# A change to a kernel

A Trainium2 kernel in raw Bass. Each change is traced through the code before it is run; then its result is given, and at the end why.

## The inputs

From the reference program:

~~~python
kernel_name = 'mk_xattn_ffn_d1_seqx_r8_0d5e2b'
~~~

The reference program's inputs, by name, type and shape:

~~~text
x: float32 [4, 256, 256]
ctx_512: float32 [4, 256, 64]
L0_xattn_W_k: float32 [64, 64]
L0_xattn_b_k: float32 [64]
L0_xattn_ln_gamma: float32 [256]
L0_xattn_ln_beta: float32 [256]
L0_ffn_router_w: float32 [32, 256]
L0_ffn_router_b: float32 [32]
L0_ffn_gate_w: float32 [32, 192, 256]
L0_ffn_up_w: float32 [32, 192, 256]
L0_ffn_down_w: float32 [32, 256, 192]
L0_ffn_shared_gate_w: float32 [192, 256]
L0_ffn_shared_up_w: float32 [192, 256]
L0_ffn_shared_down_w: float32 [256, 192]
~~~

## The kernel

This version passes the check below. Parts that the changes do not touch are left out, as marked.

~~~python
from contextlib import ExitStack
import concourse.bass as bass
from concourse import mybir
F32 = mybir.dt.float32
BF16 = mybir.dt.bfloat16
I32 = mybir.dt.int32
U32 = mybir.dt.uint32
ALU = mybir.AluOpType
ACT = mybir.ActivationFunctionType
AX = mybir.AxisListType
P = 128
B, S, H = 4, 256, 256
D = 64
NE, TOPK, I = 32, 4, 192
ROUTED_SCALE = 1.8
T = B * S
NT = T // P
TB = S // P
HALF = NT // 2
RSQRT_BITS = 0x5F3759DF
HC = H // P
GU = 2 * I
ROUTES = T * TOPK
PAIRS = NE // 2
HALF_ROWS = 64
SPILL_PAIRS = 15
OFTEN = 4
SPILL_SLOTS = 64
TILES = NE + SPILL_SLOTS // 2
SLOTS = 8
RING = 8
LEAD = 3
GROUP = 4
SHARED = NE
LATE = 20
I0, I1 = 128, 64
LN_EPS, SIM_EPS = 1e-5, 1e-6
SIM_SCALE = float(H) ** -0.5
def build(nc, x, ctxT, wkT, bk, gamma, beta, routerT, router_b, w_gu, w_da, w_db, out):
    es = ExitStack()
    with es:
        def sb(name, shape, dt=F32):
            return es.enter_context(nc.sbuf_tensor(name, shape, dt))
        def pb(name):
            return es.enter_context(nc.psum_tensor(name, [P, 512], F32))
        def sem(name):
            return es.enter_context(nc.semaphore(name))
        rows_d = nc.dram_tensor("rows_d", [T, H], F32, kind="Internal").ap()
        y_d = nc.dram_tensor("y_d", [ROUTES + TILES * P, H], F32, kind="Internal").ap()
# ... lines 50 to 52 left out
        SCRATCH = (NE - LATE) * HC * GU
        at = [0]
        def scratch(parts, words, dt=F32):
            a = wgu[0:parts, LATE * HC * GU + at[0]:LATE * HC * GU + at[0] + words]
            at[0] += words
            assert at[0] <= SCRATCH
            return a if dt == F32 else a.bitcast(dt)
        ctxT_s = scratch(D + 1, T)
        wkT_s = scratch(D + 1, D)
        kvT = scratch(D, T)
        kv = scratch(P, NT * D)
        outT = scratch(D, T)
        gam = scratch(P, S)
        bet = scratch(P, S)
        z1 = scratch(P, 2 * S).rearrange("p (b s) -> p b s", b=2)
        z2 = scratch(P, NT * S).rearrange("p (k s) -> p k s", k=NT)
        logits = scratch(P, NT * NE).rearrange("p (k e) -> p k e", k=NT)
        stats = scratch(P, NT * 6).rearrange("p (k s) -> p k s", k=NT)
        mv_s = scratch(P, NT * 2).rearrange("p (k s) -> p k s", k=NT)
        rs_s = scratch(P, NT)
        newton = scratch(P, 3 * HALF).rearrange("p (v k) -> p v k", v=3)
        at[0] = 0
        NC = NT * TOPK
# ... lines 76 to 86 left out
        pre = scratch(P, 2 * (16 + NE)).rearrange("p (b e) -> p b e", b=2)
# ... lines 88 to 102 left out
        xres = sb("xres", [P, NT, H])
        xn = sb("xn", [P, NT, H])
        xnT = sb("xnT", [P, HC, T])
# ... lines 106 to 108 left out
        ident = sb("ident", [P, P])
# ... lines 110 to 116 left out
        mv = sb("mv", [P, NT, 2])
        rs = sb("rs", [P, NT])
        nmax = sb("nmax", [P, NT])
        esum = sb("esum", [P, NT])
        rsum = sb("rsum", [P, NT])
# ... lines 122 to 138 left out
        ps_x = [pb(f"ps_x{n}") for n in range(2)]
        ps_g = [pb(f"ps_g{n}") for n in range(2)]
        ps_h = [pb(f"ps_h{n}") for n in range(2)]
        ps_y = [pb(f"ps_y{n}") for n in range(2)]
        x_in = [sem(f"x_in{n}") for n in range(2)]
        ctx_in, affine_in, router_in = sem("ctx_in"), sem("affine_in"), sem("router_in")
# ... lines 145 to 147 left out
        dve_const, pool_const = sem("dve_const"), sem("pool_const")
        xn_ready = sem("xn_ready")
        xT_done, xT_copied = sem("xT_done"), sem("xT_copied")
        kvT_done, kv_done, kv_copied = sem("kvT_done"), sem("kv_done"), sem("kv_copied")
        oT_done, oT_copied = sem("oT_done"), sem("oT_copied")
        sim_done, sim_read, z_ready, exp_done = sem("sim_done"), sem("sim_read"), sem("z_ready"), sem("exp_done")
        x2_ready, logit_done, logit_copied = sem("x2_ready"), sem("logit_done"), sem("logit_copied")
        top_ready, wexp_done, rows_in = sem("top_ready"), sem("wexp_done"), sem("rows_in")
# ... lines 156 to 158 left out
        dve_step, pool_step = sem("dve_step"), sem("pool_step")
# ... lines 160 to 172 left out
        def w_down1(e):
            at = e % 2 * I1
            return wdb[at:at + I1, e // 2, :]
# ... lines 176 to 185 left out
        block = es.enter_context(nc.Block())
        @block.sync
        def _(sp):
            xv = x.rearrange("(k p) h -> p k h", p=P)
            sp.dma_start(xres[:, 0:4, :], xv[:, 0:4, :]).then_inc(x_in[0], 16)
            sp.dma_start(ctxT_s[0:D, :], ctxT).then_inc(ctx_in, 16)
            sp.dma_start(wkT_s[0:D, :], wkT).then_inc(ctx_in, 16)
            sp.dma_start(wkT_s[D:D + 1, :], bk).then_inc(ctx_in, 16)
            sp.dma_start(xres[:, 4:8, :], xv[:, 4:8, :]).then_inc(x_in[1], 16)
            sp.dma_start(gam, gamma.to_broadcast([P, S])).then_inc(affine_in, 16)
            sp.dma_start(bet, beta.to_broadcast([P, S])).then_inc(affine_in, 16)
            sp.dma_start(rt_w[:, :, :], routerT).then_inc(router_in, 16)
            sp.dma_start(rt_b[:, :], router_b).then_inc(router_in, 16)
            by_pair = w_db[:, 0:NE * H].rearrange("i (m t h) -> i m t h", t=2, h=H)
            def load_group(g):
                a, b, done = g * GROUP, (g + 1) * GROUP, w_group[g]
                sp.dma_start(wgu[:, a * HC * GU:b * HC * GU], w_gu[:, a * HC * GU:b * HC * GU]).then_inc(done, 16)
                sp.dma_start(wda[:, a * H:b * H], w_da[:, a * H:b * H]).then_inc(done, 16)
                for t in range(2):
                    sp.dma_start(wdb[t * I1:(t + 1) * I1, a // 2:b // 2, :], by_pair[:, a // 2:b // 2, t, :]).then_inc(done, 16)
            sp.dma_start(w_up_all(SHARED), w_gu[:, SHARED * HC * GU:(SHARED + 1) * HC * GU]).then_inc(w_shared, 16)
            sp.dma_start(w_down0(SHARED), w_da[:, SHARED * H:(SHARED + 1) * H]).then_inc(w_shared, 16)
            sp.dma_start(w_down1(SHARED), w_db[:, SHARED * H:(SHARED + 1) * H]).then_inc(w_shared, 16)
            for g in range(LATE // GROUP):
                load_group(g)
            rv = rows_d.rearrange("(k p) h -> p k h", p=P)
            for n in range(2):
                sp.wait_ge(x2_ready, 4 * n + 4)
                sp.dma_start(rv[:, 4 * n:4 * n + 4, :], xn[:, 4 * n:4 * n + 4, :]).then_inc(rows_in, 16)
# ... lines 215 to 249 left out
        def _(pool):
            g = nc.gpsimd
            g.memset(ident[:, :], 0.0).then_inc(pool_step, 1)
            g.memset(lower[:, :], 1.0).then_inc(pool_step, 1)
            g.memset(ones[:, :], 1.0)
            pool.wait_ge(pool_step, 2)
            g.affine_select(out=ident[:, :], in_=ident[:, :], compare_op=ALU.not_equal, fill=1.0,
                            base=0, pattern=[[-1, P]], channel_multiplier=1)
            g.affine_select(out=lower[:, :], in_=lower[:, :], compare_op=ALU.is_gt, fill=0.0,
                            base=0, pattern=[[1, P]], channel_multiplier=-1)
            g.iota(iota_f[:, :], pattern=[[1, P]], base=0, channel_multiplier=0, allow_small_or_imprecise_dtypes=True)
            g.iota(iota_b[:, :], pattern=[[1, P]], base=0, channel_multiplier=0, allow_small_or_imprecise_dtypes=True)
            g.iota(pcol[:, :], pattern=[[0, 1]], base=0, channel_multiplier=1, allow_small_or_imprecise_dtypes=True)
            g.iota(dummy[:, :], pattern=[[P, TILES]], base=ROUTES + P, channel_multiplier=1, allow_small_or_imprecise_dtypes=True)
            g.iota(idx[:, TILES:TILES + 2 * LEAD], pattern=[[0, 2 * LEAD]], base=0, channel_multiplier=1)
            g.iota(tile_no[:, :, :], pattern=[[TOPK, NT], [1, TOPK]], base=1, channel_multiplier=0,
                   allow_small_or_imprecise_dtypes=True).then_inc(pool_const, 1)
            pool.wait_ge(eqj_ready, 1)
            g.tensor_tensor(lists4[:, :, 1, :], eqj3, tile_no[:, :, :].rearrange("p k c -> p (k c)").unsqueeze(2)
                            .to_broadcast([P, NC, TILES]), ALU.mult).then_inc(tile_part, 1)
            def gather(j):
                g.indirect_dma_start(xg[j % RING], None, rows_d, bass.IndirectOffsetOnAxis(ap=idx[:, j:j + 1], axis=0)).then_inc(
                    gathered[j % RING], 16)
            def scatter(j):
                pool.wait_ge(r_y, j + 1)
                g.indirect_dma_start(y_d, bass.IndirectOffsetOnAxis(ap=to[:, j:j + 1], axis=0), y[:, j % 4, :], None).then_inc(
                    scattered[j % 4], 16)
            def pair(m):
                scatter(2 * m)
                scatter(2 * m + 1)
                gather(2 * (m + LEAD))
                gather(2 * (m + LEAD) + 1)
            pool.wait_ge(rows_in, 16 * 2)
            pool.wait_ge(idx_ready, 1)
            for j in range(2 * LEAD):
                gather(j)
            for m in range(PAIRS):
                pair(m)
            pool.wait_ge(spill_ready, 1)
            n_pairs = g.value_load(spills[0:1, 0:1], min_val=0, max_val=SPILL_PAIRS)
            def spill_pairs(first, end):
                for q in range(first, end):
                    with pool.If(n_pairs > q):
                        pair(PAIRS + q)
            spill_pairs(0, OFTEN)
            with pool.If(n_pairs > OFTEN):
                spill_pairs(OFTEN, SPILL_PAIRS)
        @block.scalar
        def _(act):
            a = nc.scalar
            for n in range(2):
                act.wait_ge(kvT_done, n + 1)
                a.activation(kvT[:, n * 512:(n + 1) * 512], ps_h[n][0:D, :], ACT.Copy).then_inc(kv_copied, 1)
            act.wait_ge(kv_done, 1)
            a.activation(kv, ps_y[0][:, :], ACT.Copy).then_inc(kv_copied, 1)
            def copy_xT(n):
                k = n % NT
                act.wait_ge(xT_done, n + 1)
                a.activation(xnT[:, :, k * P:(k + 1) * P], ps_x[n % 2][:, 0:HC * P].rearrange("p (c t) -> p c t", c=HC),
                             ACT.Copy).then_inc(xT_copied, 1)
            def copy_outT(b):
                act.wait_ge(oT_done, b + 1)
                a.activation(outT[:, b * S:(b + 1) * S], ps_y[(b + 1) % 2][0:D, 0:S], ACT.Copy,
                             scale=SIM_SCALE).then_inc(oT_copied, 1)
            for n in range(2):
                for k in range(n * HALF, (n + 1) * HALF):
                    copy_xT(k)
                for b in range(2 * n, 2 * n + 2):
                    copy_outT(b)
            for k in range(NT):
                act.wait_ge(z_ready, k + 1)
                a.activation(z2[:, k, :], z2[:, k, :], ACT.Exp, bias=nmax[:, k:k + 1],
                             accum_out=esum[:, k:k + 1]).then_inc(exp_done, 1)
            for k in range(NT + 1):
                if k < NT:
                    copy_xT(NT + k)
                if k >= 1:
                    act.wait_ge(logit_done, k)
                    a.activation(logits[:, k - 1, :], ps_h[(k - 1) % 2][:, 0:NE], ACT.Copy).then_inc(logit_copied, 1)
            act.wait_ge(top_ready, 1)
            a.activation(w4[:, :, :], w4[:, :, :], ACT.Exp).then_inc(wexp_done, 1)
            for s in range(NT):
                act.wait_ge(s_gu, s + 1)
                if s >= 2:
                    act.wait_ge(s_mul, s - 1)
# ... lines 335 to 369 left out
        def _(pe):
            t = nc.tensor
            pe.wait_ge(ctx_in, 48)
            pe.wait_ge(dve_const, 1)
            for n in range(2):
                t.matmul(ps_h[n][0:D, :], wkT_s, ctxT_s[:, n * 512:(n + 1) * 512], start=True, stop=True).then_inc(kvT_done, 1)
            for k in range(NT):
                last = t.matmul(ps_y[0][:, k * D:(k + 1) * D], ctxT_s[:, k * P:(k + 1) * P], wkT_s, start=True, stop=True)
            last.then_inc(kv_done, 1)
            def transpose_x(n):
                k = n % NT
                if n < NT:
                    pe.wait_ge(xn_ready, n + 1)
                else:
                    pe.wait_ge(x2_ready, k + 1)
                if n >= 2:
                    pe.wait_ge(xT_copied, n - 1)
                for c in range(HC):
                    last = t.transpose(ps_x[n % 2][:, c * P:(c + 1) * P], xn[:, k, c * P:(c + 1) * P], ident[:, :])
                last.then_inc(xT_done, 1)
            def attend(b):
                pe.wait_ge(xT_copied, 2 * b + 2)
                pe.wait_ge(kv_copied, 3)
                if b >= 2:
                    pe.wait_ge(oT_copied, b - 1)
                for c in range(TB):
                    k = TB * b + c
                    last = t.matmul(ps_y[(b + 1) % 2][0:D, 0:S], kv[:, k * D:(k + 1) * D], xnT[:, c, b * S:(b + 1) * S],
                                    start=(c == 0), stop=(c == TB - 1))
                last.then_inc(oT_done, 1)
            def sim_bank(k):
                return (ps_g, ps_y)[k // HALF][k % HALF // 2][:, k % 2 * S:(k % 2 + 1) * S]
            def similarity(k):
                b = k // TB
                pe.wait_ge(oT_copied, b + 1 if k < HALF else B)
                t.matmul(sim_bank(k), outT[:, k * P:(k + 1) * P], kvT[:, b * S:(b + 1) * S],
                         start=True, stop=True).then_inc(sim_done, 1)
            def route(k):
                pe.wait_ge(xT_copied, NT + k + 1)
                if k == 0:
                    pe.wait_ge(router_in, 32)
                if k >= 2:
                    pe.wait_ge(logit_copied, k - 1)
                for c in range(HC):
                    t.matmul(ps_h[k % 2][:, 0:NE], xnT[:, c, k * P:(k + 1) * P], rt_w[:, c, :], start=(c == 0), stop=False)
                t.matmul(ps_h[k % 2][:, 0:NE], ones_row[:, :], rt_b[:, :], start=False, stop=True).then_inc(logit_done, 1)
            pe.wait_ge(pool_const, 1)
            for k in range(HALF):
                transpose_x(k)
            for b in range(2):
                attend(b)
                similarity(2 * b)
                similarity(2 * b + 1)
            for k in range(HALF, NT):
                transpose_x(k)
            attend(2)
            attend(3)
            for k in range(HALF, NT):
                similarity(k)
            for k in range(NT + 1):
                if k < NT:
                    transpose_x(NT + k)
                if k >= 1:
                    route(k - 1)
            def shared_up(s):
                if s == 0:
                    pe.wait_ge(sim_read, NT)
# ... lines 437 to 447 left out
            def shared_down(s):
# ... lines 449 to 451 left out
                t.matmul(ps_y[s % 2][:, 0:H], shared_hT0[s % 2], w_down0(SHARED), start=True, stop=False)
                t.matmul(ps_y[s % 2][:, 0:H], shared_hT1[s % 2], w_down1(SHARED), start=False, stop=True).then_inc(s_dn, 1)
            def rank():
                pe.wait_ge(oh_ready, 1)
                pe.wait_ge(xT_copied, 2 * NT)
                for part, m in enumerate((lower, ones)):
                    for c in range(TOPK):
                        last = t.matmul(ps_x[0][:, part * NT * NE:(part + 1) * NT * NE], m[:, :], oh4[:, :, c, :],
                                        start=(c == 0), stop=(c == TOPK - 1))
                last.then_inc(rank_done, 1)
# ... lines 462 to 556 left out
        def _(dve):
            v = nc.vector
            steps = [0]
            def step_of(ins):
                steps[0] += 1
                ins.then_inc(dve_step, 1)
                return steps[0]
            def link(ins):
                dve.wait_ge(dve_step, step_of(ins))
            v.memset(ctxT_s[D:D + 1, :], 1.0).then_inc(dve_const, 1)
            v.memset(ones_row[:, :], 1.0)
            v.memset(pre[:, :, :], 0.0)
            def rsqrt(where, variance, eps):
                arg, y0, part = newton[:, 0, :], where, newton[:, 1, :]
                link(v.tensor_scalar(arg, variance, eps, None, ALU.add))
                link(v.tensor_scalar(newton[:, 2, :].bitcast(I32), arg.bitcast(I32), 1, None, ALU.arith_shift_right))
                link(v.tensor_scalar(y0.bitcast(I32), newton[:, 2, :].bitcast(I32), -1.0, float(RSQRT_BITS), ALU.mult, ALU.add))
                for n in range(3):
                    link(v.scalar_tensor_tensor(part, y0, -0.5, y0, ALU.mult, ALU.mult))
                    link(v.tensor_tensor(part, part, arg, ALU.mult))
                    last = v.scalar_tensor_tensor(y0, part, 1.5, y0, ALU.add, ALU.mult)
                    if n < 2:
                        link(last)
                return last
            def variances(m, n):
                return m[:, n * HALF:(n + 1) * HALF, 1:2].rearrange("p k o -> p (k o)")
            def normalise(k, done):
                v.tensor_scalar(xn[:, k, :], xres[:, k, :], mv[:, k, 0:1], rs[:, k:k + 1],
                                ALU.subtract, ALU.mult).then_inc(done, 1)
            for n in range(2):
                half = range(n * HALF, (n + 1) * HALF)
                dve.wait_ge(x_in[n], 16)
                for k in half:
                    last = v.bn_stats(stats[:, k, :], xres[:, k, :])
                link(last)
                for k in half:
                    last = v.bn_aggr(mv[:, k, :], stats[:, k, :])
                link(last)
                link(rsqrt(rs[:, n * HALF:(n + 1) * HALF], variances(mv, n), LN_EPS))
                for k in half:
                    normalise(k, xn_ready)
            dve.wait_ge(affine_in, 32)
            for n in range(2):
                half = range(n * HALF, (n + 1) * HALF)
                sim = {k: (ps_g, ps_y)[n][k % HALF // 2][:, k % 2 * S:(k % 2 + 1) * S] for k in half}
                for k in half:
                    dve.wait_ge(sim_done, k // 2 * 2 + 2)
                    last = v.bn_stats(stats[:, k, :], sim[k])
                link(last)
                for k in half:
                    last = v.bn_aggr(mv_s[:, k, :], stats[:, k, :])
                link(last)
                link(rsqrt(rs_s[:, n * HALF:(n + 1) * HALF], variances(mv_s, n), SIM_EPS))
                z2_step = {}
                for k in [*half, None]:
                    if k is not None:
                        if k - 2 in half:
                            dve.wait_ge(dve_step, z2_step[k - 2])
                        v.scalar_tensor_tensor(z1[:, k % 2, :], sim[k], mv_s[:, k, 0:1], gam, ALU.subtract, ALU.mult).then_inc(sim_read, 1)
                    before = (n + 1) * HALF - 1 if k is None else k - 1
                    if before in half:
                        dve.wait_ge(sim_read, before + 1)
                        z2_step[before] = step_of(v.scalar_tensor_tensor(
                            z2[:, before, :], z1[:, before % 2, :], rs_s[:, before:before + 1], bet, ALU.mult, ALU.add))
                    if before - 1 in half:
                        dve.wait_ge(dve_step, z2_step[before - 1])
                        v.tensor_reduce(nmax[:, before - 1:before], z2[:, before - 1, :], AX.X, ALU.max, negate=True).then_inc(z_ready, 1)
                dve.wait_ge(dve_step, z2_step[half[-1]])
                v.tensor_reduce(nmax[:, half[-1]:half[-1] + 1], z2[:, half[-1], :], AX.X, ALU.max, negate=True).then_inc(z_ready, 1)
            for n in range(2):
                half = range(n * HALF, (n + 1) * HALF)
                dve.wait_ge(exp_done, (n + 1) * HALF)
                link(v.reciprocal(rsum[:, half[0]:half[0] + HALF], esum[:, half[0]:half[0] + HALF]))
                dve.wait_ge(xn_ready, (n + 1) * HALF)
                for k in half:
                    last = v.scalar_tensor_tensor(xres[:, k, :], z2[:, k, :], rsum[:, k:k + 1], xres[:, k, :], ALU.mult, ALU.add)
                link(last)
                for k in half:
                    last = v.bn_stats(stats[:, k, :], xres[:, k, :])
                link(last)
                for k in half:
                    last = v.bn_aggr(mv[:, k, :], stats[:, k, :])
                link(last)
                link(rsqrt(rs[:, n * HALF:(n + 1) * HALF], variances(mv, n), LN_EPS))
                for k in half:
                    dve.wait_ge(xT_done, k + 1)
                    normalise(k, x2_ready)
            for k in range(NT):
                dve.wait_ge(logit_copied, k + 1)
                link(v.max(top[:, k, :], logits[:, k, :]))
                last = v.max_index(topi[:, k, :], top[:, k, :], logits[:, k, :])
# ... lines 648 to 671 left out
            shared_sum(1)
            dve.wait_ge(rank_done, 1)
            ranks = ps_x[0][:, 0:NT * NE].rearrange("p (k e) -> p k e", k=NT)
            totals = ps_x[0][:, NT * NE:2 * NT * NE].rearrange("p (k e) -> p k e", k=NT)
            link(v.memset(cum[:, 0, :], 0.0))
# ... lines 677 to 773 left out
def kernel(x, ctx_512, L0_xattn_W_k, L0_xattn_b_k, L0_xattn_ln_gamma, L0_xattn_ln_beta, L0_ffn_router_w,
# ... lines 775 to 779 left out
    def all_experts(routed, shared):
        return np.concatenate([np.asarray(routed), np.asarray(shared)[None]], axis=0)
# ... lines 782 to 784 left out
    arrays = {
        "x": np.asarray(x).reshape(T, H),
        "ctxT": np.asarray(ctx_512).transpose(2, 0, 1).reshape(D, T),
# ... lines 788 to 799 left out
    ins = [nc.dram_tensor(n, a.shape, mybir.dt.from_np(a.dtype), kind="ExternalInput").ap() for n, a in arrays.items()]
    out = nc.dram_tensor("out", (T, H), F32, kind="ExternalOutput").ap()
# ... lines 802 to 805 left out
~~~

## The check

Each version is built for the chip and then run in the instruction-level simulator with its race detector on. The run must end, and the outputs must be finite and agree with the reference within bounds. A version can fail by a data race, a semaphore race, a deadlock, NaN or inf, wrong values, a read of memory that it has not written, or a refusal by the build. The simulator fills memory that was never written with NaN and refuses most reads of bytes that still belong to an earlier tile. The race detector takes semaphore waits and drains, with what follows from them, as order. Queue order serves between TensorE's matmuls and transposes, except in the row-tile case below; on another engine it does not order a compute instruction's write after an earlier compute instruction's read, whatever the distance. It also counts as data races, when nothing orders them, two engines on one PSUM bank and 32-partition quadrant, reads included; two matmuls from different row tiles of one tiling mode into one bank and quadrant; and two Pool instructions in which different Q7 cores both read or both write the same 16 partitions, the cores being counted from each operand's start partition. A wait on an engine's compute instruction covers its earlier compute instructions. Most reads of SBUF or PSUM bytes last written under another tensor's name are refused, padding included.

## Change 1, to the kernel above

~~~diff
--- before.py
+++ after.py
@@ -36,7 +36,7 @@
 I0, I1 = 128, 64
 LN_EPS, SIM_EPS = 1e-5, 1e-6
 SIM_SCALE = float(H) ** -0.5
-def build(nc, x, ctxT, wkT, bk, gamma, beta, routerT, router_b, w_gu, w_da, w_db, out):
+def build(nc, x, xT, ctxT, wkT, bk, gamma, beta, routerT, router_b, w_gu, w_da, w_db, out):
     es = ExitStack()
     with es:
         def sb(name, shape, dt=F32):
@@ -59,18 +59,20 @@
             return a if dt == F32 else a.bitcast(dt)
         ctxT_s = scratch(D + 1, T)
         wkT_s = scratch(D + 1, D)
-        kvT = scratch(D, T)
+        kvT = scratch(D, B * 2 * S).rearrange("p (b g s) -> p b g s", b=B, g=2)
         kv = scratch(P, NT * D)
         outT = scratch(D, T)
-        gam = scratch(P, S)
+        gam = scratch(D, S)
         bet = scratch(P, S)
-        z1 = scratch(P, 2 * S).rearrange("p (b s) -> p b s", b=2)
+        squares = scratch(P, S)
         z2 = scratch(P, NT * S).rearrange("p (k s) -> p k s", k=NT)
         logits = scratch(P, NT * NE).rearrange("p (k e) -> p k e", k=NT)
         stats = scratch(P, NT * 6).rearrange("p (k s) -> p k s", k=NT)
-        mv_s = scratch(P, NT * 2).rearrange("p (k s) -> p k s", k=NT)
+        ctx_sum = scratch(D + 1, B)
+        sq_sum = scratch(P, NT)
+        eps_x = scratch(P, NT)
         rs_s = scratch(P, NT)
-        newton = scratch(P, 3 * HALF).rearrange("p (v k) -> p v k", v=3)
+        newton = scratch(P, 3 * NT).rearrange("p (v k) -> p v k", v=3)
         at[0] = 0
         NC = NT * TOPK
         oh = scratch(P, NC * NE // 2, BF16)
@@ -116,6 +118,7 @@
         tile_no = sb("tile_no", [P, NT, TOPK], BF16)
         mv = sb("mv", [P, NT, 2])
         rs = sb("rs", [P, NT])
+        shift = sb("shift", [P, NT])
         nmax = sb("nmax", [P, NT])
         esum = sb("esum", [P, NT])
         rsum = sb("rsum", [P, NT])
@@ -141,17 +144,18 @@
         ps_h = [pb(f"ps_h{n}") for n in range(2)]
         ps_y = [pb(f"ps_y{n}") for n in range(2)]
         x_in = [sem(f"x_in{n}") for n in range(2)]
+        xT_in = [sem(f"xT_in{n}") for n in range(2)]
         ctx_in, affine_in, router_in = sem("ctx_in"), sem("affine_in"), sem("router_in")
         w_shared = sem("w_shared")
         w_group = [sem(f"w_group{n}") for n in range(NE // GROUP)]
         w_slot = [sem(f"w_slot{n}") for n in range(SLOTS)]
         dve_const, pool_const = sem("dve_const"), sem("pool_const")
-        xn_ready = sem("xn_ready")
+        ctx_centred, kv_done, kv_copied, kvT_scaled = sem("ctx_centred"), sem("kv_done"), sem("kv_copied"), sem("kvT_scaled")
+        oT_done, oT_copied = sem("oT_done"), sem("oT_copied")
+        sim_done, sq_done, sim_read, z_ready, exp_done = sem("sim_done"), sem("sq_done"), sem("sim_read"), sem("z_ready"), sem("exp_done")
         xT_done, xT_copied = sem("xT_done"), sem("xT_copied")
-        kvT_done, kv_done, kv_copied = sem("kvT_done"), sem("kv_done"), sem("kv_copied")
-        oT_done, oT_copied = sem("oT_done"), sem("oT_copied")
-        sim_done, sim_read, z_ready, exp_done = sem("sim_done"), sem("sim_read"), sem("z_ready"), sem("exp_done")
-        x2_ready, logit_done, logit_copied = sem("x2_ready"), sem("logit_done"), sem("logit_copied")
+        x2_ready, x2_act, shift_ready = sem("x2_ready"), sem("x2_act"), sem("shift_ready")
+        logit_done, logit_copied = sem("logit_done"), sem("logit_copied")
         top_ready, wexp_done, rows_in = sem("top_ready"), sem("wexp_done"), sem("rows_in")
         oh_ready, rank_done = sem("oh_ready"), sem("rank_done")
         eqj_ready, tile_part, places_ready, idx_done = sem("eqj_ready"), sem("tile_part"), sem("places_ready"), sem("idx_done")
@@ -183,17 +187,28 @@
         h_rest = [h[:, 2 * I0:2 * I0 + I1], h[:, 2 * I0 + I1:2 * I]]
         hT_first = [hT[:, 0:P], hT[:, P:2 * P]]
         hT_rest = [hT[0:I1, 2 * P:3 * P], hT[I1:2 * I1, 2 * P:3 * P]]
+        def sim_bank(k):
+            return (ps_g, ps_y, ps_x, ps_h)[k // 2][k % 2]
+        def kvT_bank(b):
+            return sim_bank(HALF + b)[0:D, 0:S]
+        def kv_bank(b):
+            return sim_bank(HALF + b)[:, S:S + TB * D]
+        def oT_bank(b):
+            return sim_bank(HALF + b)[0:D, 0:S]
         block = es.enter_context(nc.Block())
         @block.sync
         def _(sp):
             xv = x.rearrange("(k p) h -> p k h", p=P)
-            sp.dma_start(xres[:, 0:4, :], xv[:, 0:4, :]).then_inc(x_in[0], 16)
             sp.dma_start(ctxT_s[0:D, :], ctxT).then_inc(ctx_in, 16)
             sp.dma_start(wkT_s[0:D, :], wkT).then_inc(ctx_in, 16)
             sp.dma_start(wkT_s[D:D + 1, :], bk).then_inc(ctx_in, 16)
+            for n in range(2):
+                sp.dma_start(xnT[:, :, n * 512:(n + 1) * 512], xT[:, :, n * 512:(n + 1) * 512]).then_inc(xT_in[n], 16)
+                if n == 0:
+                    sp.dma_start(gam, gamma.to_broadcast([D, S])).then_inc(affine_in, 16)
+                    sp.dma_start(xres[:, 0:4, :], xv[:, 0:4, :]).then_inc(x_in[0], 16)
+                    sp.dma_start(bet, beta.to_broadcast([P, S])).then_inc(affine_in, 16)
             sp.dma_start(xres[:, 4:8, :], xv[:, 4:8, :]).then_inc(x_in[1], 16)
-            sp.dma_start(gam, gamma.to_broadcast([P, S])).then_inc(affine_in, 16)
-            sp.dma_start(bet, beta.to_broadcast([P, S])).then_inc(affine_in, 16)
             sp.dma_start(rt_w[:, :, :], routerT).then_inc(router_in, 16)
             sp.dma_start(rt_b[:, :], router_b).then_inc(router_in, 16)
             by_pair = w_db[:, 0:NE * H].rearrange("i (m t h) -> i m t h", t=2, h=H)
@@ -209,9 +224,11 @@
             for g in range(LATE // GROUP):
                 load_group(g)
             rv = rows_d.rearrange("(k p) h -> p k h", p=P)
-            for n in range(2):
-                sp.wait_ge(x2_ready, 4 * n + 4)
-                sp.dma_start(rv[:, 4 * n:4 * n + 4, :], xn[:, 4 * n:4 * n + 4, :]).then_inc(rows_in, 16)
+            sp.wait_ge(x2_ready, 4)
+            sp.dma_start(rv[:, 0:4, :], xn[:, 0:4, :]).then_inc(rows_in, 16)
+            sp.wait_ge(x2_ready, 6)
+            sp.wait_ge(x2_act, 2)
+            sp.dma_start(rv[:, 4:8, :], xn[:, 4:8, :]).then_inc(rows_in, 16)
             sp.wait_ge(idx_done, 1)
             sp.wait_ge(spill_ready, 1)
             for g in range(LATE // GROUP, NE // GROUP):
@@ -264,6 +281,11 @@
             g.iota(idx[:, TILES:TILES + 2 * LEAD], pattern=[[0, 2 * LEAD]], base=0, channel_multiplier=1)
             g.iota(tile_no[:, :, :], pattern=[[TOPK, NT], [1, TOPK]], base=1, channel_multiplier=0,
                    allow_small_or_imprecise_dtypes=True).then_inc(pool_const, 1)
+            for b in range(B):
+                pool.wait_ge(kv_copied, 2 * b + 1)
+                if b == 0:
+                    pool.wait_ge(affine_in, 32)
+                g.tensor_tensor(kvT[:, b, 1, :], kvT[:, b, 0, :], gam, ALU.mult).then_inc(kvT_scaled, 1)
             pool.wait_ge(eqj_ready, 1)
             g.tensor_tensor(lists4[:, :, 1, :], eqj3, tile_no[:, :, :].rearrange("p k c -> p (k c)").unsqueeze(2)
                             .to_broadcast([P, NC, TILES]), ALU.mult).then_inc(tile_part, 1)
@@ -297,35 +319,54 @@
         @block.scalar
         def _(act):
             a = nc.scalar
-            for n in range(2):
-                act.wait_ge(kvT_done, n + 1)
-                a.activation(kvT[:, n * 512:(n + 1) * 512], ps_h[n][0:D, :], ACT.Copy).then_inc(kv_copied, 1)
-            act.wait_ge(kv_done, 1)
-            a.activation(kv, ps_y[0][:, :], ACT.Copy).then_inc(kv_copied, 1)
-            def copy_xT(n):
-                k = n % NT
-                act.wait_ge(xT_done, n + 1)
-                a.activation(xnT[:, :, k * P:(k + 1) * P], ps_x[n % 2][:, 0:HC * P].rearrange("p (c t) -> p c t", c=HC),
-                             ACT.Copy).then_inc(xT_copied, 1)
+            def copy_kv(b):
+                act.wait_ge(kv_done, b + 1)
+                a.activation(kvT[:, b, 0, :], kvT_bank(b), ACT.Copy, scale=1.0 / S).then_inc(kv_copied, 1)
+                a.activation(kv[:, b * TB * D:(b + 1) * TB * D], kv_bank(b), ACT.Copy, scale=1.0 / S).then_inc(kv_copied, 1)
             def copy_outT(b):
                 act.wait_ge(oT_done, b + 1)
-                a.activation(outT[:, b * S:(b + 1) * S], ps_y[(b + 1) % 2][0:D, 0:S], ACT.Copy,
-                             scale=SIM_SCALE).then_inc(oT_copied, 1)
-            for n in range(2):
-                for k in range(n * HALF, (n + 1) * HALF):
-                    copy_xT(k)
-                for b in range(2 * n, 2 * n + 2):
-                    copy_outT(b)
+                a.activation(outT[:, b * S:(b + 1) * S], oT_bank(b), ACT.Copy).then_inc(oT_copied, 1)
+            def square(k):
+                act.wait_ge(sim_done, k + 1)
+                if k >= 1:
+                    act.wait_ge(sq_done, k)
+                a.activation(squares, sim_bank(k)[:, 0:S], ACT.Square, accum_out=sq_sum[:, k:k + 1]).then_inc(sq_done, 1)
+            copy_kv(0)
+            copy_kv(1)
+            copy_outT(0)
+            copy_kv(2)
+            copy_outT(1)
+            square(0)
+            square(1)
+            copy_kv(3)
+            square(2)
+            copy_outT(2)
+            square(3)
+            copy_outT(3)
+            for k in range(HALF, NT):
+                square(k)
             for k in range(NT):
                 act.wait_ge(z_ready, k + 1)
                 a.activation(z2[:, k, :], z2[:, k, :], ACT.Exp, bias=nmax[:, k:k + 1],
                              accum_out=esum[:, k:k + 1]).then_inc(exp_done, 1)
+            def copy_xT(k):
+                act.wait_ge(xT_done, k + 1)
+                a.activation(xnT[:, :, k * P:(k + 1) * P], ps_x[k % 2][:, 0:HC * P].rearrange("p (c t) -> p c t", c=HC),
+                             ACT.Copy).then_inc(xT_copied, 1)
+            def copy_logits(k):
+                act.wait_ge(logit_done, k + 1)
+                a.activation(logits[:, k, :], ps_h[k % 2][:, 0:NE], ACT.Copy).then_inc(logit_copied, 1)
+            def normalise(k):
+                a.activation(xn[:, k, :], xres[:, k, :], ACT.Identity, bias=shift[:, k:k + 1], scale=rs[:, k:k + 1]).then_inc(x2_act, 1)
             for k in range(NT + 1):
+                if k == 4:
+                    act.wait_ge(shift_ready, 1)
+                    normalise(5)
+                    normalise(7)
                 if k < NT:
-                    copy_xT(NT + k)
+                    copy_xT(k)
                 if k >= 1:
-                    act.wait_ge(logit_done, k)
-                    a.activation(logits[:, k - 1, :], ps_h[(k - 1) % 2][:, 0:NE], ACT.Copy).then_inc(logit_copied, 1)
+                    copy_logits(k - 1)
             act.wait_ge(top_ready, 1)
             a.activation(w4[:, :, :], w4[:, :, :], ACT.Exp).then_inc(wexp_done, 1)
             for s in range(NT):
@@ -369,71 +410,71 @@
         @block.tensor
         def _(pe):
             t = nc.tensor
-            pe.wait_ge(ctx_in, 48)
-            pe.wait_ge(dve_const, 1)
-            for n in range(2):
-                t.matmul(ps_h[n][0:D, :], wkT_s, ctxT_s[:, n * 512:(n + 1) * 512], start=True, stop=True).then_inc(kvT_done, 1)
-            for k in range(NT):
-                last = t.matmul(ps_y[0][:, k * D:(k + 1) * D], ctxT_s[:, k * P:(k + 1) * P], wkT_s, start=True, stop=True)
-            last.then_inc(kv_done, 1)
-            def transpose_x(n):
-                k = n % NT
-                if n < NT:
-                    pe.wait_ge(xn_ready, n + 1)
-                else:
-                    pe.wait_ge(x2_ready, k + 1)
-                if n >= 2:
-                    pe.wait_ge(xT_copied, n - 1)
-                for c in range(HC):
-                    last = t.transpose(ps_x[n % 2][:, c * P:(c + 1) * P], xn[:, k, c * P:(c + 1) * P], ident[:, :])
-                last.then_inc(xT_done, 1)
+            def project(b):
+                pe.wait_ge(ctx_centred, b + 1)
+                t.matmul(kvT_bank(b), wkT_s, ctxT_s[:, b * S:(b + 1) * S], start=True, stop=True)
+                for c in range(TB):
+                    k = b * TB + c
+                    last = t.matmul(kv_bank(b)[:, c * D:(c + 1) * D], ctxT_s[:, k * P:(k + 1) * P], wkT_s, start=True, stop=True)
+                last.then_inc(kv_done, 1)
             def attend(b):
-                pe.wait_ge(xT_copied, 2 * b + 2)
-                pe.wait_ge(kv_copied, 3)
-                if b >= 2:
-                    pe.wait_ge(oT_copied, b - 1)
+                if b % 2 == 0:
+                    pe.wait_ge(xT_in[b // 2], 16)
+                pe.wait_ge(kv_copied, 2 * b + 2)
                 for c in range(TB):
                     k = TB * b + c
-                    last = t.matmul(ps_y[(b + 1) % 2][0:D, 0:S], kv[:, k * D:(k + 1) * D], xnT[:, c, b * S:(b + 1) * S],
+                    last = t.matmul(oT_bank(b), kv[:, k * D:(k + 1) * D], xnT[:, c, b * S:(b + 1) * S],
                                     start=(c == 0), stop=(c == TB - 1))
                 last.then_inc(oT_done, 1)
-            def sim_bank(k):
-                return (ps_g, ps_y)[k // HALF][k % HALF // 2][:, k % 2 * S:(k % 2 + 1) * S]
-            def similarity(k):
-                b = k // TB
-                pe.wait_ge(oT_copied, b + 1 if k < HALF else B)
-                t.matmul(sim_bank(k), outT[:, k * P:(k + 1) * P], kvT[:, b * S:(b + 1) * S],
-                         start=True, stop=True).then_inc(sim_done, 1)
+            def similarity(b):
+                pe.wait_ge(oT_copied, b + 1)
+                pe.wait_ge(kvT_scaled, b + 1)
+                for k in range(TB * b, TB * b + TB):
+                    t.matmul(sim_bank(k)[:, :], outT[:, k * P:(k + 1) * P], kvT[:, b, :, :].rearrange("p g s -> p (g s)"),
+                             start=True, stop=True).then_inc(sim_done, 1)
+            def transpose_x(k):
+                if k < HALF:
+                    pe.wait_ge(x2_ready, k + 1)
+                elif k % 2 == 0:
+                    pe.wait_ge(x2_ready, HALF + (k - HALF) // 2 + 1)
+                else:
+                    pe.wait_ge(x2_act, (k - HALF) // 2 + 1)
+                if k >= 2:
+                    pe.wait_ge(xT_copied, k - 1)
+                for c in range(HC):
+                    last = t.transpose(ps_x[k % 2][:, c * P:(c + 1) * P], xn[:, k, c * P:(c + 1) * P], ident[:, :])
+                last.then_inc(xT_done, 1)
             def route(k):
-                pe.wait_ge(xT_copied, NT + k + 1)
+                pe.wait_ge(xT_copied, k + 1)
                 if k == 0:
                     pe.wait_ge(router_in, 32)
+                    pe.wait_ge(sq_done, NT)
                 if k >= 2:
                     pe.wait_ge(logit_copied, k - 1)
                 for c in range(HC):
                     t.matmul(ps_h[k % 2][:, 0:NE], xnT[:, c, k * P:(k + 1) * P], rt_w[:, c, :], start=(c == 0), stop=False)
                 t.matmul(ps_h[k % 2][:, 0:NE], ones_row[:, :], rt_b[:, :], start=False, stop=True).then_inc(logit_done, 1)
-            pe.wait_ge(pool_const, 1)
-            for k in range(HALF):
-                transpose_x(k)
-            for b in range(2):
-                attend(b)
-                similarity(2 * b)
-                similarity(2 * b + 1)
-            for k in range(HALF, NT):
-                transpose_x(k)
+            pe.wait_ge(ctx_in, 48)
+            project(0)
+            project(1)
+            attend(0)
+            project(2)
+            attend(1)
+            similarity(0)
+            project(3)
+            similarity(1)
             attend(2)
             attend(3)
-            for k in range(HALF, NT):
-                similarity(k)
+            similarity(2)
+            similarity(3)
+            pe.wait_ge(pool_const, 1)
+            pe.wait_ge(sim_read, NT)
             for k in range(NT + 1):
                 if k < NT:
-                    transpose_x(NT + k)
+                    transpose_x(k)
                 if k >= 1:
                     route(k - 1)
             def shared_up(s):
-                if s == 0:
-                    pe.wait_ge(sim_read, NT)
                 if s >= 2:
                     pe.wait_ge(s_mul, s - 1)
                 for c in range(HC):
@@ -453,7 +494,7 @@
                 t.matmul(ps_y[s % 2][:, 0:H], shared_hT1[s % 2], w_down1(SHARED), start=False, stop=True).then_inc(s_dn, 1)
             def rank():
                 pe.wait_ge(oh_ready, 1)
-                pe.wait_ge(xT_copied, 2 * NT)
+                pe.wait_ge(xT_copied, NT)
                 for part, m in enumerate((lower, ones)):
                     for c in range(TOPK):
                         last = t.matmul(ps_x[0][:, part * NT * NE:(part + 1) * NT * NE], m[:, :], oh4[:, :, c, :],
@@ -563,84 +604,181 @@
                 return steps[0]
             def link(ins):
                 dve.wait_ge(dve_step, step_of(ins))
-            v.memset(ctxT_s[D:D + 1, :], 1.0).then_inc(dve_const, 1)
+            link(v.memset(ctxT_s[D:D + 1, :], 1.0))
             v.memset(ones_row[:, :], 1.0)
-            v.memset(pre[:, :, :], 0.0)
-            def rsqrt(where, variance, eps):
-                arg, y0, part = newton[:, 0, :], where, newton[:, 1, :]
-                link(v.tensor_scalar(arg, variance, eps, None, ALU.add))
-                link(v.tensor_scalar(newton[:, 2, :].bitcast(I32), arg.bitcast(I32), 1, None, ALU.arith_shift_right))
-                link(v.tensor_scalar(y0.bitcast(I32), newton[:, 2, :].bitcast(I32), -1.0, float(RSQRT_BITS), ALU.mult, ALU.add))
-                for n in range(3):
-                    link(v.scalar_tensor_tensor(part, y0, -0.5, y0, ALU.mult, ALU.mult))
-                    link(v.tensor_tensor(part, part, arg, ALU.mult))
-                    last = v.scalar_tensor_tensor(y0, part, 1.5, y0, ALU.add, ALU.mult)
-                    if n < 2:
-                        link(last)
-                return last
-            def variances(m, n):
-                return m[:, n * HALF:(n + 1) * HALF, 1:2].rearrange("p k o -> p (k o)")
-            def normalise(k, done):
-                v.tensor_scalar(xn[:, k, :], xres[:, k, :], mv[:, k, 0:1], rs[:, k:k + 1],
-                                ALU.subtract, ALU.mult).then_inc(done, 1)
+            done = {}
+            def keep(name, ins):
+                done[name] = step_of(ins)
+            def after(name):
+                dve.wait_ge(dve_step, done[name])
+            def sum_ctx(b):
+                keep(("sum", b), v.tensor_reduce(ctx_sum[:, b:b + 1], ctxT_s[:, b * S:(b + 1) * S], AX.X, ALU.add, negate=True))
+            def centre_ctx(b):
+                after(("sum", b))
+                v.tensor_scalar(ctxT_s[:, b * S:(b + 1) * S], ctxT_s[:, b * S:(b + 1) * S], float(S), ctx_sum[:, b:b + 1],
+                                ALU.mult, ALU.add).then_inc(ctx_centred, 1)
+            def moments(k):
+                v.bn_stats(stats[:, k, :], xres[:, k, :])
+            def columns(n):
+                return slice(n * HALF, (n + 1) * HALF)
+            def aggregate(n, name):
+                for k in range(n * HALF, (n + 1) * HALF):
+                    keep((name, k), v.bn_aggr(mv[:, k, :], stats[:, k, :]))
+            def variance(n):
+                return mv[:, columns(n), 1:2].rearrange("p k o -> p (k o)")
+            def rsqrt_guess(name, y0, n):
+                arg, bits = newton[:, 0, columns(n)], newton[:, 2, columns(n)]
+                after((name, "arg", n))
+                keep((name, "bits", n), v.tensor_scalar(bits.bitcast(I32), arg.bitcast(I32), 1, None, ALU.arith_shift_right))
+            def rsqrt_start(name, y0, n):
+                after((name, "bits", n))
+                keep((name, "y", n), v.tensor_scalar(y0.bitcast(I32), newton[:, 2, columns(n)].bitcast(I32), -1.0, float(RSQRT_BITS),
+                                                     ALU.mult, ALU.add))
+            def rsqrt_square(name, y0, n):
+                after((name, "y", n))
+                keep((name, "yy", n), v.scalar_tensor_tensor(newton[:, 1, columns(n)], y0, -0.5, y0, ALU.mult, ALU.mult))
+            def rsqrt_scale(name, y0, n):
+                after((name, "yy", n))
+                keep((name, "ayy", n), v.tensor_tensor(newton[:, 1, columns(n)], newton[:, 1, columns(n)], newton[:, 0, columns(n)], ALU.mult))
+            def rsqrt_step(name, y0, n):
+                after((name, "ayy", n))
+                keep((name, "y", n), v.scalar_tensor_tensor(y0, newton[:, 1, columns(n)], 1.5, y0, ALU.add, ALU.mult))
+            def scores(k):
+                after(("sim", "y", k // HALF))
+                keep(("z", k), v.scalar_tensor_tensor(z2[:, k, :], sim_bank(k)[:, S:2 * S], rs_s[:, k:k + 1], bet, ALU.mult, ALU.add))
+                dve.sem_inc(sim_read, 1)
+            def highest(k):
+                after(("z", k))
+                v.tensor_reduce(nmax[:, k:k + 1], z2[:, k, :], AX.X, ALU.max, negate=True).then_inc(z_ready, 1)
+            def inverse_sums(n):
+                dve.wait_ge(exp_done, (n + 1) * HALF)
+                keep(("rsum", n), v.reciprocal(rsum[:, columns(n)], esum[:, columns(n)]))
+            def add_attention(k):
+                after(("rsum", k // HALF))
+                keep(("x2", k), v.scalar_tensor_tensor(xres[:, k, :], z2[:, k, :], rsum[:, k:k + 1], xres[:, k, :], ALU.mult, ALU.add))
+            def moments2(k):
+                after(("x2", k))
+                keep(("stats", k), v.bn_stats(stats[:, k, :], xres[:, k, :]))
+            def aggregate2(k):
+                after(("stats", k))
+                keep(("mv", k), v.bn_aggr(mv[:, k, :], stats[:, k, :]))
+            def normalise(k):
+                v.tensor_scalar(xn[:, k, :], xres[:, k, :], mv[:, k, 0:1], rs[:, k:k + 1], ALU.subtract, ALU.mult).then_inc(x2_ready, 1)
+            dve.wait_ge(ctx_in, 48)
+            sum_ctx(0)
+            sum_ctx(1)
+            centre_ctx(0)
+            sum_ctx(2)
+            centre_ctx(1)
+            sum_ctx(3)
+            centre_ctx(2)
+            centre_ctx(3)
+            def eps_arg(n):
+                after(("var", n * HALF + HALF - 1))
+                keep(("eps", n), v.tensor_scalar(eps_x[:, columns(n)], variance(n), SIM_EPS * H, SIM_EPS * H * LN_EPS, ALU.mult, ALU.add))
+            def sim_arg(n):
+                dve.wait_ge(sq_done, (n + 1) * HALF)
+                after(("eps", n))
+                keep(("sim", "arg", n), v.scalar_tensor_tensor(newton[:, 0, columns(n)], sq_sum[:, columns(n)], 1.0 / S, eps_x[:, columns(n)],
+                                                               ALU.mult, ALU.add))
             for n in range(2):
-                half = range(n * HALF, (n + 1) * HALF)
                 dve.wait_ge(x_in[n], 16)
-                for k in half:
-                    last = v.bn_stats(stats[:, k, :], xres[:, k, :])
-                link(last)
-                for k in half:
-                    last = v.bn_aggr(mv[:, k, :], stats[:, k, :])
-                link(last)
-                link(rsqrt(rs[:, n * HALF:(n + 1) * HALF], variances(mv, n), LN_EPS))
-                for k in half:
-                    normalise(k, xn_ready)
+                for k in range(n * HALF, (n + 1) * HALF):
+                    keep(("stats", k), v.bn_stats(stats[:, k, :], xres[:, k, :]))
+                for k in range(n * HALF, (n + 1) * HALF):
+                    after(("stats", k))
+                    keep(("var", k), v.bn_aggr(mv[:, k, :], stats[:, k, :]))
+                eps_arg(n)
             dve.wait_ge(affine_in, 32)
-            for n in range(2):
-                half = range(n * HALF, (n + 1) * HALF)
-                sim = {k: (ps_g, ps_y)[n][k % HALF // 2][:, k % 2 * S:(k % 2 + 1) * S] for k in half}
-                for k in half:
-                    dve.wait_ge(sim_done, k // 2 * 2 + 2)
-                    last = v.bn_stats(stats[:, k, :], sim[k])
-                link(last)
-                for k in half:
-                    last = v.bn_aggr(mv_s[:, k, :], stats[:, k, :])
-                link(last)
-                link(rsqrt(rs_s[:, n * HALF:(n + 1) * HALF], variances(mv_s, n), SIM_EPS))
-                z2_step = {}
-                for k in [*half, None]:
-                    if k is not None:
-                        if k - 2 in half:
-                            dve.wait_ge(dve_step, z2_step[k - 2])
-                        v.scalar_tensor_tensor(z1[:, k % 2, :], sim[k], mv_s[:, k, 0:1], gam, ALU.subtract, ALU.mult).then_inc(sim_read, 1)
-                    before = (n + 1) * HALF - 1 if k is None else k - 1
-                    if before in half:
-                        dve.wait_ge(sim_read, before + 1)
-                        z2_step[before] = step_of(v.scalar_tensor_tensor(
-                            z2[:, before, :], z1[:, before % 2, :], rs_s[:, before:before + 1], bet, ALU.mult, ALU.add))
-                    if before - 1 in half:
-                        dve.wait_ge(dve_step, z2_step[before - 1])
-                        v.tensor_reduce(nmax[:, before - 1:before], z2[:, before - 1, :], AX.X, ALU.max, negate=True).then_inc(z_ready, 1)
-                dve.wait_ge(dve_step, z2_step[half[-1]])
-                v.tensor_reduce(nmax[:, half[-1]:half[-1] + 1], z2[:, half[-1], :], AX.X, ALU.max, negate=True).then_inc(z_ready, 1)
-            for n in range(2):
-                half = range(n * HALF, (n + 1) * HALF)
-                dve.wait_ge(exp_done, (n + 1) * HALF)
-                link(v.reciprocal(rsum[:, half[0]:half[0] + HALF], esum[:, half[0]:half[0] + HALF]))
-                dve.wait_ge(xn_ready, (n + 1) * HALF)
-                for k in half:
-                    last = v.scalar_tensor_tensor(xres[:, k, :], z2[:, k, :], rsum[:, k:k + 1], xres[:, k, :], ALU.mult, ALU.add)
-                link(last)
-                for k in half:
-                    last = v.bn_stats(stats[:, k, :], xres[:, k, :])
-                link(last)
-                for k in half:
-                    last = v.bn_aggr(mv[:, k, :], stats[:, k, :])
-                link(last)
-                link(rsqrt(rs[:, n * HALF:(n + 1) * HALF], variances(mv, n), LN_EPS))
-                for k in half:
-                    dve.wait_ge(xT_done, k + 1)
-                    normalise(k, x2_ready)
+            r0, r1 = ("sim", rs_s[:, columns(0)], 0), ("sim", rs_s[:, columns(1)], 1)
+            sim_arg(0)
+            rsqrt_guess(*r0)
+            rsqrt_start(*r0)
+            for _ in range(3):
+                rsqrt_square(*r0)
+                rsqrt_scale(*r0)
+                rsqrt_step(*r0)
+            scores(0)
+            scores(1)
+            highest(0)
+            scores(2)
+            highest(1)
+            sim_arg(1)
+            scores(3)
+            rsqrt_guess(*r1)
+            highest(2)
+            rsqrt_start(*r1)
+            highest(3)
+            for _ in range(3):
+                rsqrt_square(*r1)
+                rsqrt_scale(*r1)
+                rsqrt_step(*r1)
+            scores(4)
+            scores(5)
+            highest(4)
+            scores(6)
+            highest(5)
+            scores(7)
+            highest(6)
+            inverse_sums(0)
+            highest(7)
+            add_attention(0)
+            for k in range(HALF):
+                if k + 1 < HALF:
+                    add_attention(k + 1)
+                moments2(k)
+                if k >= 1:
+                    aggregate2(k - 1)
+            aggregate2(HALF - 1)
+            def row_arg(n):
+                after(("mv", n * HALF + HALF - 1))
+                keep(("row", "arg", n), v.tensor_scalar(newton[:, 0, columns(n)], variance(n), LN_EPS, None, ALU.add))
+            r0, r1 = ("row", rs[:, columns(0)], 0), ("row", rs[:, columns(1)], 1)
+            inverse_sums(1)
+            row_arg(0)
+            add_attention(4)
+            rsqrt_guess(*r0)
+            add_attention(5)
+            rsqrt_start(*r0)
+            moments2(4)
+            rsqrt_square(*r0)
+            add_attention(6)
+            rsqrt_scale(*r0)
+            moments2(5)
+            rsqrt_step(*r0)
+            add_attention(7)
+            rsqrt_square(*r0)
+            moments2(6)
+            rsqrt_scale(*r0)
+            moments2(7)
+            rsqrt_step(*r0)
+            for k in range(HALF, NT):
+                aggregate2(k)
+            rsqrt_square(*r0)
+            row_arg(1)
+            rsqrt_scale(*r0)
+            rsqrt_guess(*r1)
+            rsqrt_step(*r0)
+            rsqrt_start(*r1)
+            after(("row", "y", 0))
+            normalise(0)
+            rsqrt_square(*r1)
+            normalise(1)
+            rsqrt_scale(*r1)
+            rsqrt_step(*r1)
+            normalise(2)
+            rsqrt_square(*r1)
+            rsqrt_scale(*r1)
+            normalise(3)
+            rsqrt_step(*r1)
+            rsqrt_square(*r1)
+            rsqrt_scale(*r1)
+            rsqrt_step(*r1)
+            after(("row", "y", 1))
+            v.scalar_tensor_tensor(shift[:, columns(1)], mv[:, columns(1), 0:1].rearrange("p k o -> p (k o)"), -1.0, rs[:, columns(1)],
+                                   ALU.mult, ALU.mult).then_inc(shift_ready, 1)
+            normalise(4)
+            normalise(6)
             for k in range(NT):
                 dve.wait_ge(logit_copied, k + 1)
                 link(v.max(top[:, k, :], logits[:, k, :]))
@@ -673,6 +811,7 @@
             dve.wait_ge(rank_done, 1)
             ranks = ps_x[0][:, 0:NT * NE].rearrange("p (k e) -> p k e", k=NT)
             totals = ps_x[0][:, NT * NE:2 * NT * NE].rearrange("p (k e) -> p k e", k=NT)
+            v.memset(pre[:, :, :], 0.0)
             link(v.memset(cum[:, 0, :], 0.0))
             for k in range(NT):
                 link(v.tensor_tensor(cum[:, k + 1, :], cum[:, k, :], totals[:, k, :], ALU.add))
@@ -784,6 +923,7 @@
     down = all_experts(L0_ffn_down_w, L0_ffn_shared_down_w)
     arrays = {
         "x": np.asarray(x).reshape(T, H),
+        "xT": np.asarray(x).reshape(T, HC, P).transpose(2, 1, 0),
         "ctxT": np.asarray(ctx_512).transpose(2, 0, 1).reshape(D, T),
         "wkT": np.asarray(L0_xattn_W_k).T,
         "bk": np.asarray(L0_xattn_b_k).reshape(1, D),
~~~

### Trace

1. Hunks in order.
- Signature and arrays: new DRAM input `xT`, placed after `x`.
- Scratch: `kvT` becomes 64 x (4,2,256); `gam` shrinks to 64 rows; `z1` and `mv_s` go; `squares`, `ctx_sum`, `sq_sum`, `eps_x` come; `newton` widens. New `shift` buffer.
- Semaphores: `xT_in`, `ctx_centred`, `kvT_scaled`, `sq_done`, `x2_act`, `shift_ready` in; `xn_ready`, `kvT_done` out.
- Bank helpers over all eight banks.
- Sync: loads of `xnT`, `gam`, `bet` and row stores re-waited. Pool: gamma product. Scalar: copies, squares, two normalisations. PE: new order. DVE: rewritten up to the routing; `pre` memset moved after `rank_done`.

2. Scratch space. `SCRATCH` = 12*2*384 = 9216 words. The sum is 1024+64+2048+512+1024+256+256+256+2048+256+48+4+8+8+8+24 = 7844. The assertion holds. The old layout ended at 7060, so the second layout may now overlap more of the first; that bears on `pre`, in step 10.

3. Algebra. `centre_ctx` forms S*ctx - sum. Row D becomes 256*1-256 = 0, so the bias vanishes from the centred keys. The copies scale by 1/S. With kv centred over its 256 positions, `attend` on raw x equals the product with x minus its row mean, apart from the missing rs and SIM_SCALE. The old normalisation of r*scale*raw with SIM_EPS equals raw/sqrt(var(raw) + SIM_EPS*H*(var_x+LN_EPS)). `eps_arg` computes exactly `SIM_EPS * H` times variance plus `SIM_EPS * H * LN_EPS`. Mean over keys is zero, so `sq_sum`/S is the variance. Multiplying keys by gamma gives the second 256 columns that `scores` scales and shifts. The values agree up to rounding.

4. `xT`: reshape (T,2,128), transpose (2,1,0) gives [p,c,t] = x[t,c*128+p], the layout of `xnT`. Both dictionary and signature put it second. `attend(0)` waits `xT_in[0]` for columns 0 to 511, `attend(2)` waits `xT_in[1]`. `copy_xT` later overwrites `xnT` after `xT_done`, a PE increment behind every attend, so the overwrite is ordered.

5. Who writes ctx before PE reads? DVE links the ones-row memset, waits `ctx_in` 48, sums, then `after(("sum", b))` and centres in place. PE waits `ctx_centred` b+1 and `ctx_in` 48. `ctx_sum` has the same 65 rows as its reader. Closed.

6. Could the engines deadlock? PE: P0 P1 A0 P2 A1 S0 P3 S1 A2 A3 S2 S3. ACT: kv0 kv1 oT0 kv2 oT1 q0 q1 kv3 q2 oT2 q3 oT3 q4..q7. oT0 needs A0, which needs `kv_copied` 2. kv2 needs P2, after A0. q0 needs S0, which needs `oT_copied` 1 and `kvT_scaled` 1; Pool supplies that from `kv_copied` 1 and `affine_in` 32. kv3 needs P3, past S0. q2 needs S1: `oT_copied` 2 and `kvT_scaled` 2 (from `kv_copied` 3). oT2 needs A2 with `kv_copied` 6; oT3 needs A3 with 8. S2 and S3 need `oT_copied` 3 and 4. Every wait has an earlier source, so the chain advances.

7. Banks. Batch b's project and attend use x0, x1, h0, h1 for b = 0..3. `kvT_bank` takes columns 0:256, `kv_bank` 256:384, both in one bank; the two are separate single-matmul groups. The Trainium skill says a start clears bits, not data, so earlier results remain. `attend(b)` overwrites only after both copies, `kv_copied` 2b+2. S0 writes g0,g1; S1 y0,y1; S2 x0,x1 after `oT_copied` 3; S3 h0,h1 after 4. Each matmul output is 512 fp32, one bank. Row starts are all 0.

8. Do ACT's `square` and DVE's `scores` meet on a bank? Scores 0 to 2 follow `sim_arg(0)`, which waits `sq_done` 4; scores 3 follows it too. Scores 4 to 7 follow `sim_arg(1)`, `sq_done` 8. `square(k)` waits `sim_done` k+1, and DVE inherits that order. `scores` has one PSUM input and `bet` in SBUF. Squares write one buffer repeatedly, but each waits `sq_done` k. No meeting.

9. `dve.sem_inc(sim_read, 1)` stands apart from its vector instruction. The Trainium skill warns that a sequencer increment may fire while the engine instruction is still in flight. So `pe.wait_ge(sim_read, NT)` alone might release PE while `scores` reads. The next PE instruction, though, is `transpose_x(0)`, which waits `x2_ready` 1. That increment is on `normalise(0)`, behind all scores on DVE and also behind `sq_done` 8. Routes, `shared_up` on g, `shared_down` on y, and `rank` all follow. The early increment therefore exposes nothing; only one wait, for all eight increments, reads the semaphore.

10. `pre` memset now follows `rank_done`. Its bytes' old users: ACT through the `logit_copied` waits, DVE through `oh_ready` and `rank_done`. `link(v.memset(cum...` next covers the memset before later readers. Lines 76 to 86 and 648 to 671 are left out; nothing printed contradicts the overlay.

11. DVE self-hazards. `rsqrt_guess` waits arg, `start` waits bits, `square` waits y, `scale` waits yy, `step` waits ayy. Overwriting part in `square` follows the wait on the step that read it. Row r0 gets three square/scale/step rounds; r1 also three. `row_arg(0)` reuses `newton` columns after waits on later sim steps. `aggregate2` rewrites `mv` after `eps_arg` was waited by `sim_arg`; `moments2` rewrites `stats` after the `var` waits. `row_arg(1)` waits mv 7, whose count covers 4 to 6. `add_attention` waits rsum, which waited `exp_done` 4 or 8, so z2 is final.

12. Softmax handshake: `highest` runs 0 to 7 in order, so `z_ready` matches k. `inverse_sums(0)` precedes `highest(7)` but needs only `exp_done` 4, and seven `z_ready` have been issued. `inverse_sums(1)` comes after `highest(7)`. No cycle.

13. Last normalisation. DVE order is rows 0,1,2,3,4,6: `x2_ready` reaches 6. PE needs 5 for row 4 and 6 for row 6; rows 5 and 7 wait `x2_act` 1 and 2. ACT does them at k == 4 after `shift_ready`, whose instruction follows the wait on the last rs; shift = -mean*rs, Identity with bias and scale gives the same row. DVE does not wait for ACT between, so no cycle. Sync waits 4, then 6 and 2. The old `xT_done` wait protected a previous `xn`; there is no earlier reader now.

14. Pool product: SBUF operands, 64 partitions from 0, its writes disjoint from ACT's half; each wait 2b+1 is the kvT copy. `route(0)` writes h0 after `sq_done` 8. `rank` waits `xT_copied` NT, the new total. Left-out uses of the changed semaphores cannot be judged.

15. Nothing found survives. The riskiest new access is PE's, after the detached `sim_read` increment; `pe.wait_ge(x2_ready, k + 1)` closes it. Rounding near routing ties and unprinted semaphore uses are the remaining doubt. The forecast is a pass.

Verdict before the run: it passes the check (chance of passing: 83 in 100).

### Result

The version passed the check. It also gave the right result on a Trainium2 chip.

## Why change 1 passed

A near version failed with a data race:

~~~text
PsumBankConflict: PSUM bank conflict (core 0): Activation READ(ps_h0) and the earlier PE WRITE(ps_h0) both use PSUM bank 4, partitions 0-31, and nothing orders them: the earlier instruction is PE instruction #4 and engine Activation is only synchronized with PE instructions through #3.
Prior Instruction I-2729 :  PE Matmult wait:S[ctx_centred]>=2 out=[dt.float32@ps_h0_set+256:[[512, 64], [1, 256]]] in=[dt.float32@wgu_set+15616:[[25344, 65], [1, 256]], dt.float32@wgu_set+16384:[[25344, 65], [1, 64]]] start_tensor_calc=True stop_tensor_calc=True tile_size=(128, 64) tile_position=(0, 0) 
[cut]
~~~

From that version to this one:

~~~diff
--- before.py
+++ after.py
@@ -188,12 +188,12 @@
         hT_first = [hT[:, 0:P], hT[:, P:2 * P]]
         hT_rest = [hT[0:I1, 2 * P:3 * P], hT[I1:2 * I1, 2 * P:3 * P]]
-        def kvT_bank(b):
-            return ps_h[b // 2][0:D, b % 2 * S:(b % 2 + 1) * S]
-        def kv_bank(b):
-            return ps_x[1][:, b * TB * D:(b + 1) * TB * D]
-        def oT_bank(b):
-            return (ps_x[0], ps_h[1])[b // 2][0:D, b % 2 * S:(b % 2 + 1) * S]
         def sim_bank(k):
             return (ps_g, ps_y, ps_x, ps_h)[k // 2][k % 2]
+        def kvT_bank(b):
+            return sim_bank(HALF + b)[0:D, 0:S]
+        def kv_bank(b):
+            return sim_bank(HALF + b)[:, S:S + TB * D]
+        def oT_bank(b):
+            return sim_bank(HALF + b)[0:D, 0:S]
         block = es.enter_context(nc.Block())
         @block.sync
@@ -421,5 +421,5 @@
                 if b % 2 == 0:
                     pe.wait_ge(xT_in[b // 2], 16)
-                pe.wait_ge(kv_copied, 2 * b + 2 if b < 2 else 2 * B)
+                pe.wait_ge(kv_copied, 2 * b + 2)
                 for c in range(TB):
                     k = TB * b + c
@@ -428,5 +428,5 @@
                 last.then_inc(oT_done, 1)
             def similarity(b):
-                pe.wait_ge(oT_copied, b + 1 if b < 2 else B)
+                pe.wait_ge(oT_copied, b + 1)
                 pe.wait_ge(kvT_scaled, b + 1)
                 for k in range(TB * b, TB * b + TB):
~~~

The easiest place to break is PE running ahead of ACT: `project(1)` follows `project(0)` with only `pe.wait_ge(ctx_centred, b + 1)`, so nothing makes it wait for `copy_kv(0)`. The deciding rule, from the checker's statement and the Trainium skill's PSUM page, is that two engines may not touch one bank and 32-partition quadrant unordered, even at disjoint columns.

In the near version `kvT_bank` put batches 0 and 1 in the two halves of `ps_h[0]`. `project(0)` issues three matmuls, and `kv_done` rides on the third. ACT's read of `ps_h0`, likely `copy_kv(0)`'s kvT copy, is thus synchronized through PE #3. PE #4 is `project(1)`'s first matmul, printed with `S[ctx_centred]>=2` and `ps_h0_set+256`.

Here `sim_bank(HALF + b)` gives batches 0 to 3 the banks `ps_x[0]`, `ps_x[1]`, `ps_h[0]`, `ps_h[1]`. `project(1)` cannot meet batch 0's copies. Reuse inside a batch is closed by `pe.wait_ge(kv_copied, 2 * b + 2)` before `attend(b)`. Before `similarity(2)` and `similarity(3)` take those banks, `pe.wait_ge(oT_copied, b + 1)` requires 3 and 4 copies, covering both banks each one overwrites.

The trace in hindsight. The forecast was right. Step 7 decided it: one bank per batch, with `kv_copied` 2b+2 and `oT_copied` 3 and 4 before reuse. It never asked the near version's question, whether `project(b + 1)` can run during `copy_kv(b)`; its bank list answers it. Step 15 ranked the `sim_read` access riskiest instead.

Step 7 is false in "the two are separate single-matmul groups": `project` issues three, one in `kvT_bank` and TB = 2 in `kv_bank`.

Step 10 rested partly on left-out lines for the overlay and `oh_ready`. The pass settles the overlay, unseen semaphore uses and rounding doubts for the check; the chip run gave the right result.

To carry over. When projections and their evacuation copies are pipelined per batch, check whether the next batch's matmul shares a PSUM bank and quadrant with the previous batch's copy; separate columns do not separate the accesses.
